# A change to a kernel

A Trainium2 kernel in raw Bass for eight cores. Each change is traced through the code before it is run; then its result is given, and at the end why.

## The inputs

From the reference program:

~~~python
kernel_name = 'mk_seq_postln_d1_jaxref_2048_bb01e1'
def setup_inputs(seed: int = 0):
    np.random.seed(seed)
    _w = jnp.asarray
    def _L0_attn_setup():
        import jax, jax.numpy as jnp
        import numpy as np
        D_MODEL = 2048
        N_HEADS = 16
        HEAD_DIM = D_MODEL // N_HEADS
        WINDOW = 256
        G = 16
        LN_EPS = 1e-05
        def _sparse_mask(T, dtype=jnp.float32):
            i = jnp.arange(T)[:, None]
            j = jnp.arange(T)[None, :]
            band = (j <= i) & (j >= i - WINDOW + 1)
            neg = jnp.array(-jnp.inf, dtype)
            mask = jnp.full((G + T, G + T), neg, dtype)
            mask = mask.at[:G, :].set(0.0)
            mask = mask.at[:, :G].set(0.0)
            mask = mask.at[G:, G:].set(jnp.where(band, jnp.array(0.0, dtype), neg))
            return mask
        key = jax.random.key(seed)
        ks = jax.random.split(key, 6)
        B, T, D = (2, 2048, D_MODEL)
        s = 1.0 / np.sqrt(D)
        return {'x': jax.random.normal(ks[0], (B, T, D), jnp.float32), 'global_tokens': jax.random.normal(ks[1], (1, G, D), jnp.float32) * 0.02, 'ln_scale': jnp.ones((D,), jnp.float32), 'ln_bias': jnp.zeros((D,), jnp.float32), 'Wq': jax.random.normal(ks[2], (D, D), jnp.float32) * s, 'Wk': jax.random.normal(ks[3], (D, D), jnp.float32) * s, 'Wv': jax.random.normal(ks[4], (D, D), jnp.float32) * s, 'Wo': jax.random.normal(ks[5], (D, D), jnp.float32) * s}
    _L0_attn_in = _L0_attn_setup()
    def _L0_ffn_setup():
        import jax, jax.numpy as jnp
        import numpy as np
        DIM = 2048
        HID = 5632
        ZERO_POINT = 128.0
        def _qlinear(x, wq, scale):
            W = (wq.astype(jnp.float32) - ZERO_POINT) * scale[:, None]
            return jnp.einsum('bsd,hd->bsh', x, W)
        key = jax.random.key(seed)
        ks = jax.random.split(key, 7)
        B, S = (4, 2048)
        sg = jax.random.uniform(ks[1], (HID,)) * (0.02 / np.sqrt(DIM)) + 0.0001
        su = jax.random.uniform(ks[3], (HID,)) * (0.02 / np.sqrt(DIM)) + 0.0001
        sd = jax.random.uniform(ks[5], (DIM,)) * (0.02 / np.sqrt(HID)) + 0.0001
        return {'x': jax.random.normal(ks[0], (B, S, DIM), dtype=jnp.float32), 'wq_gate': jax.random.randint(ks[2], (HID, DIM), 0, 256, dtype=jnp.int32), 's_gate': sg, 'wq_up': jax.random.randint(ks[4], (HID, DIM), 0, 256, dtype=jnp.int32), 's_up': su, 'wq_down': jax.random.randint(ks[6], (DIM, HID), 0, 256, dtype=jnp.int32), 's_down': sd}
    _L0_ffn_in = _L0_ffn_setup()
    _d = {
        "L0_attn_x": _L0_attn_in["x"],
        "L0_attn_global_tokens": _L0_attn_in["global_tokens"],
        "L0_attn_ln_scale": _L0_attn_in["ln_scale"],
        "L0_attn_ln_bias": _L0_attn_in["ln_bias"],
        "L0_attn_Wq": _L0_attn_in["Wq"],
        "L0_attn_Wk": _L0_attn_in["Wk"],
        "L0_attn_Wv": _L0_attn_in["Wv"],
        "L0_attn_Wo": _L0_attn_in["Wo"],
        "L0_ffn_wq_gate": _L0_ffn_in["wq_gate"],
        "L0_ffn_s_gate": _L0_ffn_in["s_gate"],
        "L0_ffn_wq_up": _L0_ffn_in["wq_up"],
        "L0_ffn_s_up": _L0_ffn_in["s_up"],
        "L0_ffn_wq_down": _L0_ffn_in["wq_down"],
        "L0_ffn_s_down": _L0_ffn_in["s_down"],
    }
    _x0 = _d["L0_attn_x"]
    _d["L0_attn_x"] = jax.random.normal(jax.random.fold_in(jax.random.key(seed), 1), (8, 2048, 2048), dtype=_x0.dtype)
    del _x0
    return _d
~~~

## The kernel

This version passes the check below. Parts that the changes do not touch are left out, as marked.

~~~python
import numpy as np
import ml_dtypes
import concourse.bass as bass
import concourse.mybir as mybir
from concourse.bass_utils import run_bass_kernel_spmd
F32 = mybir.dt.float32
BF16 = mybir.dt.bfloat16
I32 = mybir.dt.int32
AX = mybir.AxisListType
AF = mybir.ActivationFunctionType
ALU = mybir.AluOpType
bfdt = ml_dtypes.bfloat16
D = 2048
T = 2048
NH = 16
HD = 128
G = 16
HID = 5632
NHB = HID // 128
NCK = NHB // 4
WIN = 256
NT = T // 128
NB = T // 512
ND = D // 128
EPS = 1e-5
QSCALE = float(HD) ** -0.5
NEG = -1.0e30
KB = 1024
SW = 400
class Sem:
    def __init__(self, nc, name):
        self.g = nc.semaphore(name)
        self.h = self.g.__enter__()
        self.n = 0
    @property
    def tok(self):
        return (self, self.n)
class Queues:
    def __init__(self, done):
        self.done = done
        self.q = {w: [] for w in ("pe", "dve", "act", "sp", "pool")}
        self.seen = {}
    def _need(self, who, toks):
        need = []
        for tk in toks:
            if tk is not None and tk[1] > self.seen.get((who, tk[0]), 0):
                self.seen[(who, tk[0])] = tk[1]
                need.append(tk)
        return need
    def op(self, who, fn, *toks, inc=True):
        need = self._need(who, toks)
        sem = self.done[who] if inc else None
        if sem is not None:
            sem.n += 1
        self.q[who].append((need, fn, sem, 1))
        return (sem, sem.n) if sem is not None else None
    def dma(self, who, sem, out, in_, *toks):
        need = self._need(who, toks)
        sem.n += 16
        self.q[who].append((need, lambda e: e.dma_start(out=out, in_=in_), sem, 16))
        return (sem, sem.n)
    def wait(self, who, *toks):
        self.q[who].append((self._need(who, toks), None, None, 0))
    def emit(self, blk):
        for who, put in (("pe", blk.tensor), ("dve", blk.vector), ("act", blk.scalar),
                         ("sp", blk.sync), ("pool", blk.gpsimd)):
            def body(e, items=self.q[who]):
                for need, fn, sem, k in items:
                    for s, n in need:
                        e.wait_ge(s.h, n)
                    if fn is not None:
                        ins = fn(e)
                        if sem is not None:
                            ins.then_inc(sem.h, k)
            put(body)
def build_nc():
    nc = bass.Bass("TRN2", target_bir_lowering=False)
    x_in = nc.dram_tensor("x", [T, D], F32, kind="ExternalInput").ap()
    g_in = nc.dram_tensor("g", [128, ND * G], F32, kind="ExternalInput").ap()
    lnw_in = nc.dram_tensor("lnw", [128, ND], F32, kind="ExternalInput").ap()
    lnb_in = nc.dram_tensor("lnb", [128, ND], F32, kind="ExternalInput").ap()
    wq_in = nc.dram_tensor("wq", [NH, 128, D], F32, kind="ExternalInput").ap()
    wk_in = nc.dram_tensor("wk", [NH, 128, D], F32, kind="ExternalInput").ap()
    wv_in = nc.dram_tensor("wv", [NH // 2, 128, ND * 256], F32, kind="ExternalInput").ap()
    wo_in = nc.dram_tensor("wo", [4, 128, ND * 512], F32, kind="ExternalInput").ap()
    wg_in = nc.dram_tensor("wg", [NHB, 128, D], I32, kind="ExternalInput").ap()
    wu_in = nc.dram_tensor("wu", [NHB, 128, D], I32, kind="ExternalInput").ap()
    wd_in = nc.dram_tensor("wd", [4, NCK, 128, 2048], I32, kind="ExternalInput").ap()
    sg_in = nc.dram_tensor("sgv", [128, NHB], F32, kind="ExternalInput").ap()
    su_in = nc.dram_tensor("suv", [128, NHB], F32, kind="ExternalInput").ap()
    sd_in = nc.dram_tensor("sdv", [128, D], F32, kind="ExternalInput").ap()
    id_in = nc.dram_tensor("ident", [128, 128], BF16, kind="ExternalInput").ap()
    mk_in = nc.dram_tensor("mask", [128, 256], F32, kind="ExternalInput").ap()
    out_dram = nc.dram_tensor("out", [T, D], F32, kind="ExternalOutput").ap()
    r2_dram = nc.dram_tensor("r2sp", [T, D], F32, kind="Internal").ap()
    ao_dram = nc.dram_tensor("aosp", [NH, 128, T], BF16, kind="Internal").ap()
    v2_dram = nc.dram_tensor("v2sp", [4, 8, 128, 512], F32, kind="Internal").ap()
    def sems(name, n):
        return [Sem(nc, "%s%d" % (name, i)) for i in range(n)]
    s_c = sems("s_c", 4)
    s_g = Sem(nc, "s_g")
    s_sd = Sem(nc, "s_sd")
    s_x = sems("s_x", 4)
    s_wqk = sems("s_wqk", 4)
    s_wv = Sem(nc, "s_wv")
    s_ao = sems("s_ao", 2)
    s_wos = sems("s_wos", 4)
    s_aob = sems("s_aob", 4)
    s_xr = sems("s_xr", 2)
    s_r2s = sems("s_r2s", 2)
    s_gu = sems("s_gu", 3)
    s_wd = sems("s_wd", 10)
    s_v2s = sems("s_v2s", 8)
    s_v2l = sems("s_v2l", 2)
    s_r2l = sems("s_r2l", 2)
    s_r2b = sems("s_r2b", 8)
    s_out = sems("s_out", 2)
    Q = Queues({"pe": Sem(nc, "s_pe"), "dve": Sem(nc, "s_dve"), "act": Sem(nc, "s_act"),
                "sp": None, "pool": Sem(nc, "s_pool")})
    op, dma = Q.op, Q.dma
    from contextlib import ExitStack
    outer = ExitStack()
    def sba(name, cols, dt):
        return outer.enter_context(nc.sbuf_tensor(name, [128, cols], dt))
    ident = sba("identt", 128, BF16)
    lnw = sba("lnwt", ND, F32)
    lnb = sba("lnbt", ND, F32)
# ... lines 128 to 131 left out
    pb = [outer.enter_context(nc.psum_tensor("pb%d" % i, [128, 512], F32)) for i in range(8)]
    base = (nc.sbuf_base + 63) // 64 * 64
    def at(name, cols, dt, off):
        return nc.alloc_sbuf_tensor_at(name, [128, cols], dt, offset=base + off)
    X2, HM, GU, WD, TP, SD = 0, 64 * KB, 152 * KB, 176 * KB, 192 * KB, 196 * KB
    xnfm = at("xnfmt", ND * T, BF16, X2)
    xt = [at("xt%d" % i, D, F32, HM + 8 * KB * i) for i in range(4)]
    n1 = [at("n1t%d" % i, D, BF16, HM + 32 * KB + 4 * KB * i) for i in range(8)]
    wqk = [at("wqkt%d" % i, D, BF16, HM + 64 * KB + 4 * KB * i) for i in range(4)]
    wvt = at("wvt", ND * 256, BF16, WD + 8 * KB)
    qb = [at("qbt%d" % i, T, BF16, GU + (16 - 16 * i) * KB) for i in range(2)]
    kb = [at("kbt%d" % i, T, BF16, GU + (20 - 16 * i) * KB) for i in range(2)]
    vb = [at("vbt%d" % i, NT * 256, BF16, (WD, GU + 8 * KB)[i]) for i in range(2)]
    A0 = HM + 80 * KB
    sm = [at("smx%d" % i, SW, F32, A0 + 1600 * i) for i in range(3)]
    pt = [at("ptt%d" % i, 512, BF16, A0 + 4800 + 1024 * i) for i in range(3)]
    A1 = TP
    pn = [at("pnt%d" % i, 512, BF16, A1 + 1024 * i) for i in range(3)]
    aostg = [at("aostg%d" % i, 512, BF16, A1 + 3072 + 1024 * i) for i in range(2)]
    vg = [at("vgt%d" % i, 256, BF16, A1 + 5120 + 512 * i) for i in range(2)]
    kg = [at("kgt%d" % i, G, BF16, A1 + 6144 + 64 * i) for i in range(2)]
    rsum = [at("rsumt%d" % i, 4, F32, A1 + 6272 + 32 * i) for i in range(3)]
    mask = at("maskt", 256, F32, A1 + 6400)
    g_fm = at("g_fmt", ND * G, BF16, A1 + 7424)
    xn2 = [at("xn2t%d" % p, ND * 1024, BF16, X2 + 32 * KB * p) for p in range(2)]
    hmid = at("hmidt", NHB * 1024, BF16, HM)
    woT = at("woTt", 4 * ND * 512, BF16, HM)
    aob = [at("aobt%d" % i, NH * 256, BF16, o) for i, o in enumerate(
        (HM + 64 * KB, HM + 72 * KB, X2 + 56 * KB, HM + 80 * KB))]
    gut = [(at("wgt%d" % i, D, BF16, GU + 8 * KB * i),
            at("wut%d" % i, D, BF16, GU + 8 * KB * i + 4 * KB)) for i in range(3)]
    n2t = [at("n2t%d" % i, D, BF16, SD + 4 * KB * i) for i in range(2)]
    wdt = [at("wdt%d" % i, D, BF16, WD + 4 * KB * i) for i in range(4)]
    wdt += [at("wdx%d" % i, D, BF16, GU + 4 * KB * i) for i in range(6)]
    v1t = [at("v1t%d" % i, D, F32, WD + 8 * KB * i) for i in range(2)]
# ... lines 167 to 172 left out
    def stat_slot(i):
        o = i * 32
        return dict(st=smt[:, o:o + 24], ag=smt[:, o + 24:o + 26], mean=smt[:, o + 24:o + 25],
                    var=smt[:, o + 25:o + 26], sq=smt[:, o + 26:o + 27],
                    rstd=smt[:, o + 27:o + 28], blk=lambda k: smt[:, o + 6 * k:o + 6 * k + 6])
    def rstd_of(sl, *toks):
        t1 = op("dve", lambda e: e.bn_aggr(sl["ag"], sl["st"]), *toks)
        t2 = op("act", lambda e: e.activation(sl["sq"], sl["var"], AF.Sqrt,
                                              bias=epsv[:, 0:1]), t1)
        return op("dve", lambda e: e.reciprocal(sl["rstd"], sl["sq"]), t2)
    def rstd_exp_ln(sl, *toks):
        t1 = op("dve", lambda e: e.bn_aggr(sl["ag"], sl["st"]), *toks)
        t2 = op("act", lambda e: e.activation(sl["sq"], sl["var"], AF.Ln, bias=epsv[:, 0:1]), t1,
                t_eps)
        return op("act", lambda e: e.activation(sl["rstd"], sl["sq"], AF.Exp, scale=-0.5), t2)
    t_id = dma("act", s_c[0], ident[:, :], id_in[:, :])
    dma("act", s_c[1], lnw[:, :], lnw_in[:, :])
    t_ln = dma("act", s_c[1], lnb[:, :], lnb_in[:, :])
    t_mask = dma("act", s_c[2], mask[:, :], mk_in[:, :])
    t_eps = op("dve", lambda e: e.memset(epsv[:, :], EPS))
    for b in pn + vg:
        t_zero = op("dve", lambda e, b=b: e.memset(b[:, :], 0.0))
    t_x1 = {}
    t_n1 = {}
    t_n1free = {}
    t_wqk = {}
    t_wqkfree = {}
    t_wv = {}
    t_wvfree = {}
    def load_x1(tt):
        t_x1[tt] = dma("sp", s_x[tt % 4], xt[tt % 4][:, :], x_in[tt * 128:(tt + 1) * 128, :],
                       t_n1.get(tt - 4))
    def wslot(h, q):
        return 2 * (h % 2) + q
    def load_wqk(h, *toks):
        for q, src in ((0, wk_in), (1, wq_in)):
            s = wslot(h, q)
            t_wqk[(h, q)] = dma("pool", s_wqk[s], wqk[s][:, :], src[h],
                                t_wqkfree.get((h - 2, q)), *toks)
    def load_wv(j):
        t_wv[j] = dma("pool", s_wv, wvt[:, :], wv_in[j], t_wvfree.get(j - 1))
    for tt in range(4):
        load_x1(tt)
    t_g = dma("pool", s_g, g_fm[:, :], g_in[:, :])
    load_wqk(0, t_x1[2])
    load_wv(0)
    bfree = {}
    t_rstd1 = {}
    def ln1_stats(tt):
        sl = stat_slot(tt % 4)
        for e4 in range(4):
            t1 = op("dve", lambda e, e4=e4: e.bn_stats(
                sl["blk"](e4), xt[tt % 4][:, e4 * 512:(e4 + 1) * 512]), t_x1[tt])
        t_rstd1[tt] = rstd_exp_ln(sl, t1)
    def ln1_norm(tt):
        sl = stat_slot(tt % 4)
        t_n1[tt] = op("dve", lambda e: e.tensor_scalar(
            n1[tt % 8][:, :], xt[tt % 4][:, :], sl["mean"], sl["rstd"], ALU.subtract, ALU.mult),
            t_rstd1[tt], t_n1free.get(tt - 8))
        if tt + 4 < NT:
            load_x1(tt + 4)
    t_xn = {}
    trb = {k: pb[k][:, :].bitcast(BF16) for k in (2, 3, 4, 5, 6, 7)}
    def transposed(tiles, banks):
        n = len(tiles)
        per = 4 // n
        w = n * 128
        for g in range(ND // per):
            k, who = banks[g % len(banks)]
            def f(e, g=g, k=k):
                for m in range(per):
                    for i, tt in enumerate(tiles):
                        c = g * per + m
                        o = (m * n + i) * 128
                        ins = e.transpose(trb[k][:, o:o + 128],
                                          n1[tt % 8][:, c * 128:(c + 1) * 128], ident[:, :])
                return ins
            t1 = op("pe", f, t_id, *[t_n1[tt] for tt in tiles], bfree.get(k))
            for tt in tiles:
                t_n1free[tt] = t1
            for m in range(per):
                c = g * per + m
                dst = xnfm[:, c * T + tiles[0] * 128:c * T + tiles[0] * 128 + w]
                src = trb[k][:, m * w:(m + 1) * w]
                if who == "act":
                    t2 = op("act", lambda e, c=c, dst=dst, src=src: e.activation(
                        dst, src, AF.Identity, scale=lnw[:, c:c + 1], bias=lnb[:, c:c + 1]),
                        t1, t_ln)
                else:
                    t2 = op("dve", lambda e, c=c, dst=dst, src=src: e.tensor_scalar(
                        dst, src, lnw[:, c:c + 1], lnb[:, c:c + 1], ALU.mult, ALU.add), t1, t_ln)
            bfree[k] = t2
            t_xn.setdefault(tiles[0] // 4, {})[who] = t2
            yield 4
    t_kq = {}
    t_kg = {}
    t_v = {}
    t_vg = {}
    t_s = {}
    t_pv = {}
    npj = [0]
    def pj_bank():
        npj[0] += 1
        return (0, 1)[npj[0] % 2]
    def proj_kq(h, q, b):
        w = wqk[wslot(h, q)]
        bank = pj_bank()
        dst = (kb, qb)[q][h % 2]
        for dc in range(ND):
            t1 = op("pe", lambda e, dc=dc: e.matmul(
                pb[bank][:, :], w[:, dc * 128:(dc + 1) * 128],
                xnfm[:, dc * T + b * 512:dc * T + (b + 1) * 512],
                start=(dc == 0), stop=(dc == ND - 1)),
                t_wqk[(h, q)], *t_xn[b].values(), bfree.get(bank), inc=(dc == ND - 1))
            if dc < ND - 1:
                yield 2
        t_wqkfree[(h, q)] = t1
        bfree[bank] = t_kq[(h, q, b)] = op("act", lambda e: e.activation(
            dst[:, b * 512:(b + 1) * 512], pb[bank][:, :], AF.Copy,
            scale=QSCALE if q else 1.0), t1, t_s.get((h - 2, NT - 1)))
        yield 2
    def proj_kg(h):
        w = wqk[wslot(h, 0)]
        bank = pj_bank()
        def f(e):
            for dc in range(ND):
                ins = e.matmul(pb[bank][:, 0:G], w[:, dc * 128:(dc + 1) * 128],
                               g_fm[:, dc * G:(dc + 1) * G], start=(dc == 0), stop=(dc == ND - 1))
            return ins
        t1 = op("pe", f, t_wqk[(h, 0)], t_g, bfree.get(bank))
        bfree[bank] = t_kg[h] = op("act", lambda e: e.copy(kg[h % 2][:, :], pb[bank][:, 0:G]),
                                   t1, t_s.get((h - 2, NT - 1)))
        yield 2
    def proj_v(j, tt, who):
        bank = pj_bank()
        dst = vb[j % 2]
        for dc in range(ND):
            t1 = op("pe", lambda e, dc=dc: e.matmul(
                pb[bank][:, 0:256], xnfm[:, dc * T + tt * 128:dc * T + (tt + 1) * 128],
                wvt[:, dc * 256:(dc + 1) * 256], start=(dc == 0), stop=(dc == ND - 1)),
                t_wv[j], *t_xn[tt // 4].values(), bfree.get(bank), inc=(dc == ND - 1))
            if dc < ND - 1:
                yield 1
        t_wvfree[j] = t1
        out = dst[:, tt * 256:(tt + 1) * 256]
        if who == "act":
            t2 = op("act", lambda e: e.copy(out, pb[bank][:, 0:256]), t1,
                    t_pv.get((2 * j - 3, NT - 1)))
        else:
            t2 = op("dve", lambda e: e.tensor_copy(out, pb[bank][:, 0:256]), t1,
                    t_pv.get((2 * j - 3, NT - 1)))
        bfree[bank] = t_v[(j, tt)] = t2
        yield 1
    def proj_vg(j):
        bank = pj_bank()
        def f(e):
            for dc in range(ND):
                ins = e.matmul(pb[bank][0:G, 0:256], g_fm[:, dc * G:(dc + 1) * G],
                               wvt[:, dc * 256:(dc + 1) * 256], start=(dc == 0), stop=(dc == ND - 1))
            return ins
        t1 = op("pe", f, t_wv[j], t_g, bfree.get(bank))
        t_wvfree[j] = t1
        bfree[bank] = t_vg[j] = op("dve", lambda e: e.tensor_copy(vg[j % 2][0:G, :], pb[bank][0:G, 0:256]),
                                   t1, t_zero, t_pv.get((2 * j - 3, NT - 1)))
        yield 16
    t_exp = {}
    t_p = {}
    t_t = {}
    t_pt = {}
    t_ao = {}
    units = []
    def lo_of(t):
        return max(2 - t, 0) * 128
    def u_scores(u):
        h, t = units[u]
        lo, par, bank = lo_of(t), h % 2, 2 + u % 2
        def f(e):
            e.matmul(pb[bank][:, lo:384], qb[par][:, t * 128:(t + 1) * 128],
                     kb[par][:, (t - 2) * 128 + lo:(t + 1) * 128], start=True, stop=True)
            return e.matmul(pb[bank][:, 384:SW], qb[par][:, t * 128:(t + 1) * 128], kg[par][:, :],
                            start=True, stop=True)
        t1 = op("pe", f, t_kq[(h, 0, t // 4)], t_kq[(h, 1, t // 4)], t_kg[h], bfree.get(bank))
        t_s[(h, t)] = t1
        s, r = sm[u % 3], rsum[u % 3]
        if lo == 0:
            edge = pb[bank][:, :].rearrange("p (a k) -> p a k", a=2)[:, :, 0:128]
            mk = mask[:, :].rearrange("p (a k) -> p a k", a=2)
        else:
            edge = pb[bank][:, 256:384]
            mk = mask[:, 128:256]
        t2 = op("dve", lambda e: e.tensor_tensor(edge, edge, mk, ALU.add), t1, t_mask)
        t3 = op("dve", lambda e: e.tensor_reduce(r[:, 0:1], pb[bank][:, lo:SW], AX.X, ALU.max,
                                                 negate=True), t2, t_exp.get(u - 3))
        bfree[bank] = t_exp[u] = op("act", lambda e: e.activation(
            s[:, lo:SW], pb[bank][:, lo:SW], AF.Exp, bias=r[:, 0:1], scale=1.0,
            accum_out=r[:, 1:2]), t3, t_p.get(u - 3))
    def u_norm(u):
        h, t = units[u]
        lo = lo_of(t)
        s, r = sm[u % 3], rsum[u % 3]
        t1 = op("dve", lambda e: e.reciprocal(r[:, 2:3], r[:, 1:2]), t_exp[u])
        t_p[u] = op("dve", lambda e: e.tensor_scalar(
            pn[u % 3][:, lo:SW], s[:, lo:SW], r[:, 2:3], None, ALU.mult), t1, t_zero, t_t.get(u - 3))
    def u_trans(u):
        h, t = units[u]
        lo, k = lo_of(t), 4 if h == 0 else 4 + 2 * (u % 2)
        def f(e):
            for j in range(lo // 128, 4):
                ins = e.transpose(trb[k][:, j * 128:(j + 1) * 128],
                                  pn[u % 3][:, j * 128:(j + 1) * 128], ident[:, :])
            return ins
        t_t[u] = op("pe", f, t_p[u], bfree.get(k))
        bfree[k] = t_pt[u] = op("act", lambda e: e.copy(pt[u % 3][:, lo:512], trb[k][:, lo:512]),
                     t_t[u], t_pv.get(units[u - 3]) if u >= 3 else None)
    def u_pv(u):
        h, t = units[u]
        lo, j, o = lo_of(t), h // 2, (h % 2) * 128
        k = 5 if h == 0 else 5 + 2 * ((u // 4) % 2)
        def f(e):
            for c in range(lo // 128, 4):
                if c < 3:
                    kt = t - 2 + c
                    w = vb[j % 2][:, kt * 256 + o:kt * 256 + o + 128]
                else:
                    w = vg[j % 2][:, o:o + 128]
                ins = e.matmul(pb[k][:, (t % 4) * 128:(t % 4 + 1) * 128], w,
                               pt[u % 3][:, c * 128:(c + 1) * 128], start=(c == lo // 128), stop=(c == 3))
            return ins
        t_pv[(h, t)] = op("pe", f, t_pt[u], t_v[(j, t)], t_vg[j], bfree.get(k))
        if t % 4 == 3:
            b = (h * 4 + t // 4)
            bfree[k] = op("dve", lambda e: e.tensor_copy(aostg[b % 2][:, :], pb[k][:, :]),
                          t_pv[(h, t)], t_ao.get(b - 2))
            t_ao[b] = dma("sp", s_ao[b % 2], ao_dram[h][:, (t // 4) * 512:(t // 4 + 1) * 512],
                          aostg[b % 2][:, :], bfree[k])
    def draw(stream, weight):
        while weight > 0:
            w = next(stream, None)
            if w is None:
                return
            weight -= w
    def step(unit, stream, weight):
        u = None
        if unit is not None:
            units.append(unit)
            u = len(units) - 1
            u_scores(u)
            nstep[0] = u
        else:
            nstep[0] += 1
        n = nstep[0]
        if 0 <= n - 1 < len(units):
            u_norm(n - 1)
        draw(stream, weight / 3)
        if 0 <= n - 2 < len(units):
            u_trans(n - 2)
        draw(stream, weight / 3)
        if 0 <= n - 3 < len(units):
            u_pv(n - 3)
        draw(stream, weight / 3)
    nstep = [0]
    def chain(*gens):
        for g in gens:
            for w in g:
                yield w
    def weave(main, side, every):
        have = 0
        for w in main:
            have += w
            yield w
            if have >= every:
                have -= every
                x = next(side, None)
                if x is not None:
                    yield x
        for x in side:
            yield x
    def kq(h, b):
        return chain(proj_kq(h, 0, b), proj_kq(h, 1, b))
    def vt(j, tiles, who):
        return chain(*[proj_v(j, tt, who) for tt in tiles])
    BIG = 1 << 30
    AA = ((6, "act"), (7, "act"))
    AD = ((6, "act"), (7, "dve"))
    def run(*gens):
        draw(chain(*gens), BIG)
    def ln1_next():
        tt = lnq[0]
        lnq[0] += 1
        if tt + 1 < NT:
            ln1_stats(tt + 1)
        ln1_norm(tt)
    lnq = [0]
    ln1_stats(0)
    for tt in range(4):
        ln1_next()
        run(transposed([tt], AA))
    load_wqk(1, t_x1[6])
    ln1_next()
    run(proj_kg(0), kq(0, 0))
    ln1_next()
    run(proj_vg(0), vt(0, range(0, 2), "act"), transposed([4, 5], AD))
    ln1_next()
    run(vt(0, range(2, 4), "act"))
    ln1_next()
    run(transposed([6, 7], AD))
    ln1_next()
    run(kq(0, 1))
    ln1_next()
    st = weave(vt(0, range(4, 8), "act"), transposed([8, 9], AD), 8)
    run(st)
    ln1_next()
    run(proj_kg(1), kq(1, 0))
    ln1_next()
    st = weave(kq(1, 1), transposed([10, 11], AD), 8)
    for t in range(0, 4):
        step((0, t), st, 16)
    run(st)
    ln1_next()
    st = chain(kq(0, 2), vt(0, range(8, 12), "act"))
    for t in range(4, 6):
        step((0, t), st, 16)
    ln1_next()
    for t in range(6, 8):
        step((0, t), st, 16)
    run(weave(st, transposed([12, 13], AD), 8))
    ln1_next()
    ln1_next()
    st = weave(kq(1, 2), transposed([14, 15], AD), 8)
    for t in range(8, 12):
        step((0, t), st, 16)
    run(st)
    st = chain(kq(0, 3), vt(0, range(12, 16), "act"), kq(1, 3))
    draw(st, 96)
    for t in range(12, 16):
        step((0, t), st, 24)
    draw(st, BIG)
    t_xt_done = t_n1[NT - 1]
    t_n1_done = t_n1free[NT - 1]
    t_wo = [None] * 4
    def load_wo(i):
        sl, ch = i // 4, i % 4
        c0 = ch * ND * 128
        t_wo[sl] = dma("pool", s_wos[sl],
                       woT[:, sl * ND * 512 + c0:sl * ND * 512 + c0 + ND * 128],
                       wo_in[sl][:, c0:c0 + ND * 128], t_xt_done, t_n1_done)
# ... lines 519 to 521 left out
    AOB = (0, 1, 2, 3, 0, 1, 3, 0)
# ... lines 523 to 526 left out
    def load_aob(b):
        t_aob[b] = dma("sp", s_aob[AOB[b]],
                       aob[AOB[b]][:, :].rearrange("p (h k) -> p h k", h=NH),
                       ao_dram[:, :, b * 256:(b + 1) * 256].rearrange("h p k -> p h k"),
                       *[t_aofree[i] for i in range(b) if AOB[i] == AOB[b]], t_ao[4 * (NH - 1) + b // 2],
                       (t_proj_done if b else t_wqkfree[(NH - 2, 1)]),
                       *(t_attn if AOB[b] == 3 else ()))
    def load_x(tt):
        t_x[tt] = dma("sp", s_xr[tt % 2], v1t[tt % 2][:, :],
                      x_in[tt * 128:(tt + 1) * 128, :], t_r2.get(tt - 2),
                      t_wvfree[NH // 2 - 1], t_pv[(NH - 3, NT - 1)])
    order = iter([(h, t) for h in range(1, NH) for t in range(NT)])
    for h in range(2, NH):
        j = h // 2
        for b in range(NB):
            v = []
            if h == 2:
                v = [vt(1, range(4 * b, 4 * b + 4), "dve")]
            elif h % 2 == 0:
                v = [vt(j, range(8 + 2 * b, 10 + 2 * b), "dve")]
            elif j + 1 < NH // 2:
                v = [vt(j + 1, range(2 * b, 2 * b + 2), "dve")]
            head = [proj_kg(h)] if b == 0 else []
            if b == 0:
                gens = head + [kq(h, b)] + v
            else:
                gens = head + v + [kq(h, b)]
            if h == 2 and b == 0:
                gens.append(proj_vg(1))
            if h % 2 == 1 and j + 1 < NH // 2 and b == NB - 1:
                gens.append(proj_vg(j + 1))
            weight = 64 + (64 if h == 2 else 32 if v else 0)
            st = chain(*gens)
            i = (h - 2) * NB + b
            n = 5 if i % 4 == 1 and i < 48 else 4
            draw(st, 12)
            for _ in range(n):
                step(next(order), st, (weight - 12) / n)
            if h == NH - 1 and b == 2:
                load_aob(0)
                load_x(0)
                load_x(1)
            draw(st, BIG)
            if i % 3 == 2 and i // 3 < 16:
                load_wo(i // 3)
        if h % 2 == 0 and j + 1 < NH // 2:
            load_wv(j + 1)
        if h + 2 < NH:
            load_wqk(h + 2)
    t_proj_done = (Q.done["pe"], Q.done["pe"].n)
    t_sd = [None]
    t_gul = {}
    t_guw = {}
# ... lines 580 to 583 left out
    def load_gu(p, hb, *toks):
        s = hb % 3
        dma("pool", s_gu[s], gut[s][0][:, :], wg_in[hb], t_attn[0], *toks)
        t_gul[(p, hb)] = dma("pool", s_gu[s], gut[s][1][:, :], wu_in[hb])
    def center(tile, *toks):
        return op("dve", lambda e: e.tensor_scalar(tile[:, :], tile[:, :], -128.0, None,
                                                   ALU.add), *toks)
    def center_gu(p, hb):
        center(gut[hb % 3][0], t_gul[(p, hb)])
        t_guw[(p, hb)] = center(gut[hb % 3][1])
    t_n2 = {}
    t_n2free = {}
    t_xn2 = {}
    trv = [trb[6], trb[7]]
    def transpose_quarter(tt, b):
        p, tl = tt // 8, tt % 8
        bank = 6 + b % 2
        def f(e):
            for k in range(4):
                c = 4 * b + k
                ins = e.transpose(trv[bank - 6][:, k * 128:(k + 1) * 128],
                                  n2t[tt % 2][:, c * 128:(c + 1) * 128], ident[:, :])
            return ins
        t1 = op("pe", f, t_n2[tt], bfree.get(bank))
        t_n2free[tt] = t1
        dst = xn2[p][:, :].rearrange("p (c k) -> p c k", c=ND)
        bfree[bank] = t_xn2[tt] = op("act", lambda e: e.copy(
            dst[:, 4 * b:4 * b + 4, tl * 128:(tl + 1) * 128],
            trv[bank - 6][:, 0:512].rearrange("p (c k) -> p c k", c=4)), t1)
    def wo_tile(tt):
# ... lines 614 to 616 left out
        for e4 in range(4):
            bank = e4 % (2 if tt == 0 else 4)
            for hc in range(NH):
                t1 = op("pe", lambda e, e4=e4, bank=bank, hc=hc: e.matmul(
                    pb[bank][:, :],
                    aob[AOB[b]][:, hc * 256 + half * 128:hc * 256 + half * 128 + 128],
# ... lines 623 to 676 left out
                def f(e, gu=gu, bank=bank, tc=tc):
                    for dc in range(ND):
                        ins = e.matmul(pb[bank][:, :], w[gu][:, dc * 128:(dc + 1) * 128],
                                       xn2[p][:, dc * 1024 + tc * 512:dc * 1024 + tc * 512 + 512],
                                       start=(dc == 0), stop=(dc == ND - 1))
                    return ins
# ... lines 683 to 701 left out
    def gate_up(p, hook):
        for hb in range(NHB):
            hook(hb)
            gate_up_block(p, hb)
# ... lines 706 to 708 left out
    def nwd(p):
        return 4 if p == 0 else 10
    def load_wd(p, k, *toks):
        b = k % nwd(p)
        t_wdl[(p, k)] = dma("pool", s_wd[b], wdt[b][:, :], wd_in[k // NCK, k % NCK], *toks)
    def center_wd(p, k):
        t_wdw[(p, k)] = center(wdt[k % nwd(p)], t_wdl[(p, k)])
    def down_mm(p, k, ti, first, last, *toks):
        def f(e):
            for j in range(4):
                hb = (k % NCK) * 4 + j
                ins = e.matmul(pb[ti][:, :],
                               hmid[:, hb * 1024 + ti * 128:hb * 1024 + (ti + 1) * 128],
                               wdt[k % nwd(p)][:, j * 512:(j + 1) * 512],
                               start=(first and j == 0), stop=(last and j == 3))
            return ins
        return op("pe", f, t_wdw[(p, k)], *toks)
    def after_chunk(p, k, t1, tail_hook):
        t_dn[(p, k)] = t1
        n = nwd(p)
        if k + n < 4 * NCK:
            load_wd(p, k + n, t1)
        tail_hook(k)
        if k + 2 < 4 * NCK:
            center_wd(p, k + 2)
# ... lines 734 to 752 left out
    def ln3_load(ti):
        s = ti % 2
        last = [t_v2s[(e, j)] for e in range(3, 4) for j in range(8)] if ti < 2 else []
        a = dma("sp", s_v2l[s], v2at[s][:, :].rearrange("p (e k) -> p e k", e=4),
                v2_dram[:, ti].rearrange("e p k -> p e k"),
                t_v2s[(0, ti)], t_v2s[(1, ti)], t_v2s[(2, ti)], t_v2s[(3, ti)],
                t_lnst.get(ti - 2), *last)
        b = dma("sp", s_r2l[s], r2at[s][:, :], r2_dram[ti * 128:(ti + 1) * 128, :],
                t_r2[ti], t_lnst.get(ti - 2))
        t_lnld[ti] = (a, b)
# ... lines 763 to 766 left out
        t1 = op("dve", lambda e: e.tensor_tensor(v[:, :], v[:, :], r2at[s][:, :], ALU.add),
                *t_lnld[ti])
# ... lines 769 to 783 left out
        def evac(e4, ti, t1):
            s = ti % 2
            vs = v2bt[ti][:, e4 * 512:(e4 + 1) * 512]
            bfree[ti] = op("dve", lambda e: e.tensor_tensor(
                silt[s][:, :], pb[ti][:, :], sd_bc[:, e4 * 512:(e4 + 1) * 512], ALU.mult),
                t1, sil_free.get(s))
            who = "pool" if e4 < 3 else "dve"
            t_add[ti] = sil_free[s] = op(who, lambda e: e.tensor_tensor(vs, vs, silt[s][:, :], ALU.add),
                                         bfree[ti], t_res[ti])
        def stats(e4, ti):
            sl = stat_slot(ti)
            t_st[ti] = op("dve", lambda e: e.bn_stats(
                sl["blk"](e4), v2bt[ti][:, e4 * 512:(e4 + 1) * 512]), t_add[ti])
        def finish_tile(ti):
            sl = stat_slot(ti)
            v = v2bt[ti]
            t3 = rstd_of(sl, t_st[ti])
            n = 4 if ti == 7 else 1
            w = D // n
            for q in range(n):
                part = v[:, q * w:(q + 1) * w]
                t4 = op("dve", lambda e, part=part: e.tensor_scalar(
                    part, part, sl["mean"], sl["rstd"], ALU.subtract, ALU.mult), t3)
                dma(("sp", "act")[q % 2], s_out[(ti + q) % 2],
                    out_dram[(8 + ti) * 128:(9 + ti) * 128, q * w:(q + 1) * w], part, t4)
# ... lines 809 to 830 left out
    def hook_a(hb):
        if hb == 1:
            for b in range(4):
                transpose_quarter(NT - 1, b)
            t_sd[0] = dma("sp", s_sd, sd_bc[:, :], sd_in[:, :], t_n2free[NT - 1], t_n2free[NT - 2])
        if hb == NHB - 1:
            for k in range(4):
                load_wd(0, k, t_r2[NT - 1], t_r2[NT - 2])
            center_wd(0, 0)
            center_wd(0, 1)
    gate_up(0, hook_a)
    def hook_d(k):
        if k == 4 * NCK - 10:
            for hb in range(3):
                load_gu(1, hb, t_gu[(0, NHB - 1)])
        if k == 4 * NCK - 3:
            center_gu(1, 0)
            center_gu(1, 1)
# ... lines 849 to 851 left out
    def hook_b(hb):
        if hb >= 3 and hb % 5 == 3 and hb // 5 < 8:
            ti = hb // 5
            ln3_tile(ti)
            if ti + 2 < 8:
                ln3_load(ti + 2)
        if hb == NHB - 1:
            for k in range(4):
                load_wd(1, k, t_dn[(0, 4 * NCK - 1)])
# ... lines 861 to 871 left out
def host_prepare(L0_attn_x, L0_attn_global_tokens, L0_attn_ln_scale, L0_attn_ln_bias,
                 L0_attn_Wq, L0_attn_Wk, L0_attn_Wv, L0_attn_Wo,
                 L0_ffn_wq_gate, L0_ffn_s_gate, L0_ffn_wq_up, L0_ffn_s_up,
                 L0_ffn_wq_down, L0_ffn_s_down):
    ac = np.ascontiguousarray
    x = np.asarray(L0_attn_x, dtype=np.float32)
    g = ac(np.asarray(L0_attn_global_tokens, np.float32).reshape(G, ND, 128)
           .transpose(2, 1, 0).reshape(128, ND * G))
    lnw = ac(np.asarray(L0_attn_ln_scale, np.float32).reshape(ND, 128).T)
    lnb = ac(np.asarray(L0_attn_ln_bias, np.float32).reshape(ND, 128).T)
    def warr(w, nslice, csz):
        return ac(np.asarray(w, np.float32).T.reshape(ND, 128, nslice, csz)
                  .transpose(2, 1, 0, 3).reshape(nslice, 128, ND * csz))
    def warr_i(w, nslice, csz):
        return ac(np.asarray(w, np.int32).T.reshape(ND, 128, nslice, csz)
                  .transpose(2, 1, 0, 3).reshape(nslice, 128, ND * csz).astype(np.int32))
    wq = warr(L0_attn_Wq, NH, HD)
    wk = warr(L0_attn_Wk, NH, HD)
    wv = warr(L0_attn_Wv, NH // 2, 256)
    wo = warr(L0_attn_Wo, 4, 512)
    wg = warr_i(L0_ffn_wq_gate, NHB, 128)
    wu = warr_i(L0_ffn_wq_up, NHB, 128)
    wd = ac(np.asarray(L0_ffn_wq_down, np.int32).T.reshape(NCK, 4, 128, 4, 512)
            .transpose(3, 0, 2, 1, 4).reshape(4, NCK, 128, 2048))
    sg = ac(np.asarray(L0_ffn_s_gate, np.float32).reshape(NHB, 128).T)
    su = ac(np.asarray(L0_ffn_s_up, np.float32).reshape(NHB, 128).T)
    sd = ac(np.broadcast_to(np.asarray(L0_ffn_s_down, np.float32).reshape(1, D), (128, D)))
    ident = np.eye(128, dtype=bfdt)
    row = np.arange(128)[:, None]
    col = np.arange(128)[None, :]
    mask = np.concatenate([np.where(col > row, 0.0, NEG), np.where(col <= row, 0.0, NEG)],
                          axis=1).astype(np.float32)
    shared = dict(g=g, lnw=lnw, lnb=lnb, wq=wq, wk=wk, wv=wv, wo=wo,
                  wg=wg, wu=wu, wd=wd, sgv=sg, suv=su, sdv=sd,
                  ident=ident, mask=mask)
    in_maps = []
    for core in range(8):
        m = dict(shared)
        m["x"] = ac(x[core])
        in_maps.append(m)
    return in_maps
_NC_CACHE = {}
def kernel(**inputs):
    in_maps = host_prepare(**inputs)
    if "nc" not in _NC_CACHE:
        _NC_CACHE["nc"] = build_nc()
    nc = _NC_CACHE["nc"]
    res = run_bass_kernel_spmd(nc, in_maps, core_ids=list(range(8)))
    out = np.stack([np.asarray(res.results[i]["out"]) for i in range(8)], axis=0)
    return out.astype(np.float32)
~~~

## The check

Each version is built for the chip and then run in the instruction-level simulator with its race detector on. The run must end, and the outputs must be finite and agree with the reference within bounds. A version can fail by a data race, a semaphore race, a deadlock, NaN or inf, wrong values, a read of memory that it has not written, or a refusal by the build. The simulator fills memory that was never written with NaN and refuses most reads of bytes that still belong to an earlier tile.

## Change 1, to the kernel above

~~~diff
--- before.py
+++ after.py
@@ -6,6 +6,7 @@
 F32 = mybir.dt.float32
 BF16 = mybir.dt.bfloat16
 I32 = mybir.dt.int32
+I16 = mybir.dt.int16
 AX = mybir.AxisListType
 AF = mybir.ActivationFunctionType
 ALU = mybir.AluOpType
@@ -91,6 +92,7 @@
     sd_in = nc.dram_tensor("sdv", [128, D], F32, kind="ExternalInput").ap()
     id_in = nc.dram_tensor("ident", [128, 128], BF16, kind="ExternalInput").ap()
     mk_in = nc.dram_tensor("mask", [128, 256], F32, kind="ExternalInput").ap()
+    ms_in = nc.dram_tensor("msplit", [128, 256], BF16, kind="ExternalInput").ap()
     out_dram = nc.dram_tensor("out", [T, D], F32, kind="ExternalOutput").ap()
     r2_dram = nc.dram_tensor("r2sp", [T, D], F32, kind="Internal").ap()
     ao_dram = nc.dram_tensor("aosp", [NH, 128, T], BF16, kind="Internal").ap()
@@ -146,9 +148,13 @@
     sm = [at("smx%d" % i, SW, F32, A0 + 1600 * i) for i in range(3)]
     pt = [at("ptt%d" % i, 512, BF16, A0 + 4800 + 1024 * i) for i in range(3)]
     A1 = TP
-    pn = [at("pnt%d" % i, 512, BF16, A1 + 1024 * i) for i in range(3)]
+    pn = [at("pnt%d" % i, 256, BF16, A1 + 512 * i) for i in range(3)]
+    pg = [at("pgt%d" % i, 128, BF16, A1 + 1536 + 256 * i) for i in range(2)]
+    zg = at("zgt", 256, BF16, A1 + 2048)
+    msplit = at("msplitt", 256, BF16, A1 + 2560)
     aostg = [at("aostg%d" % i, 512, BF16, A1 + 3072 + 1024 * i) for i in range(2)]
-    vg = [at("vgt%d" % i, 256, BF16, A1 + 5120 + 512 * i) for i in range(2)]
+    vg = [[at("vgt%d" % (4 * i + k), 256, BF16, A1 + 8192 + 512 * (4 * i + k)) for k in range(4)]
+          for i in range(2)]
     kg = [at("kgt%d" % i, G, BF16, A1 + 6144 + 64 * i) for i in range(2)]
     rsum = [at("rsumt%d" % i, 4, F32, A1 + 6272 + 32 * i) for i in range(3)]
     mask = at("maskt", 256, F32, A1 + 6400)
@@ -190,7 +196,8 @@
     t_ln = dma("act", s_c[1], lnb[:, :], lnb_in[:, :])
     t_mask = dma("act", s_c[2], mask[:, :], mk_in[:, :])
     t_eps = op("dve", lambda e: e.memset(epsv[:, :], EPS))
-    for b in pn + vg:
+    t_msplit = dma("act", s_c[2], msplit[:, :], ms_in[:, :])
+    for b in pg + pt + vg[0] + vg[1] + [zg]:
         t_zero = op("dve", lambda e, b=b: e.memset(b[:, :], 0.0))
     t_x1 = {}
     t_n1 = {}
@@ -323,18 +330,40 @@
                     t_pv.get((2 * j - 3, NT - 1)))
         bfree[bank] = t_v[(j, tt)] = t2
         yield 1
+    t_vgz = {}
     def proj_vg(j):
         bank = pj_bank()
         def f(e):
-            for dc in range(ND):
-                ins = e.matmul(pb[bank][0:G, 0:256], g_fm[:, dc * G:(dc + 1) * G],
-                               wvt[:, dc * 256:(dc + 1) * 256], start=(dc == 0), stop=(dc == ND - 1))
+            for i in range(2):
+                for dc in range(ND):
+                    ins = e.matmul(pb[bank][:, i * G:(i + 1) * G],
+                                   wvt[:, dc * 256 + i * 128:dc * 256 + (i + 1) * 128],
+                                   g_fm[:, dc * G:(dc + 1) * G], start=(dc == 0), stop=(dc == ND - 1))
             return ins
         t1 = op("pe", f, t_wv[j], t_g, bfree.get(bank))
         t_wvfree[j] = t1
-        bfree[bank] = t_vg[j] = op("dve", lambda e: e.tensor_copy(vg[j % 2][0:G, :], pb[bank][0:G, 0:256]),
-                                   t1, t_zero, t_pv.get((2 * j - 3, NT - 1)))
-        yield 16
+        z = zg[:, :].rearrange("p (i u k) -> p i u k", i=2, u=4)
+        for u in range(4):
+            t2 = op("act", lambda e, u=u: e.copy(
+                z[:, :, u, 0:G], pb[bank][:, 0:2 * G].rearrange("p (i k) -> p i k", i=2)),
+                t1, t_zero, t_vg.get(j - 1))
+        bfree[bank] = t_vgz[j] = t2
+        yield 4
+    def turn_vg(j):
+        bank = pj_bank()
+        dst = pb[bank][:, :].bitcast(BF16)
+        def f(e):
+            for i in range(2):
+                ins = e.transpose(dst[:, i * 128:(i + 1) * 128], zg[:, i * 128:(i + 1) * 128],
+                                  ident[:, :])
+            return ins
+        t1 = op("pe", f, t_vgz[j], bfree.get(bank))
+        for u in range(4):
+            t2 = op("act", lambda e, u=u: e.copy(
+                vg[j % 2][u][32 * u:32 * u + G, :], dst[32 * u:32 * u + G, 0:256]),
+                t1, t_zero, t_pv.get((2 * j - 3, NT - 1)))
+        bfree[bank] = t_vg[j] = t2
+        yield 1
     t_exp = {}
     t_p = {}
     t_t = {}
@@ -342,25 +371,26 @@
     t_ao = {}
     units = []
     def lo_of(t):
-        return max(2 - t, 0) * 128
+        return 256 if t == 0 else 128
     def u_scores(u):
         h, t = units[u]
         lo, par, bank = lo_of(t), h % 2, 2 + u % 2
+        s0 = max(2 - t, 0) * 128
         def f(e):
-            e.matmul(pb[bank][:, lo:384], qb[par][:, t * 128:(t + 1) * 128],
-                     kb[par][:, (t - 2) * 128 + lo:(t + 1) * 128], start=True, stop=True)
+            e.matmul(pb[bank][:, s0:384], qb[par][:, t * 128:(t + 1) * 128],
+                     kb[par][:, (t - 2) * 128 + s0:(t + 1) * 128], start=True, stop=True)
             return e.matmul(pb[bank][:, 384:SW], qb[par][:, t * 128:(t + 1) * 128], kg[par][:, :],
                             start=True, stop=True)
         t1 = op("pe", f, t_kq[(h, 0, t // 4)], t_kq[(h, 1, t // 4)], t_kg[h], bfree.get(bank))
         t_s[(h, t)] = t1
         s, r = sm[u % 3], rsum[u % 3]
-        if lo == 0:
-            edge = pb[bank][:, :].rearrange("p (a k) -> p a k", a=2)[:, :, 0:128]
-            mk = mask[:, :].rearrange("p (a k) -> p a k", a=2)
+        own = pb[bank][:, 256:384]
+        if t >= 2:
+            t2 = op("dve", lambda e: e.copy_predicated(
+                own, mask[:, 0:128].bitcast(I32), pb[bank][:, 0:128]), t1, t_mask)
         else:
-            edge = pb[bank][:, 256:384]
-            mk = mask[:, 128:256]
-        t2 = op("dve", lambda e: e.tensor_tensor(edge, edge, mk, ALU.add), t1, t_mask)
+            t2 = op("dve", lambda e: e.tensor_tensor(own, own, mask[:, 128:256], ALU.add),
+                    t1, t_mask)
         t3 = op("dve", lambda e: e.tensor_reduce(r[:, 0:1], pb[bank][:, lo:SW], AX.X, ALU.max,
                                                  negate=True), t2, t_exp.get(u - 3))
         bfree[bank] = t_exp[u] = op("act", lambda e: e.activation(
@@ -371,32 +401,49 @@
         lo = lo_of(t)
         s, r = sm[u % 3], rsum[u % 3]
         t1 = op("dve", lambda e: e.reciprocal(r[:, 2:3], r[:, 1:2]), t_exp[u])
+        op("dve", lambda e: e.tensor_scalar(
+            pn[u % 3][:, lo - 128:256], s[:, lo:384], r[:, 2:3], None, ALU.mult),
+            t1, t_t.get(u - 3))
         t_p[u] = op("dve", lambda e: e.tensor_scalar(
-            pn[u % 3][:, lo:SW], s[:, lo:SW], r[:, 2:3], None, ALU.mult), t1, t_zero, t_t.get(u - 3))
+            pg[u // 4 % 2][:, 32 * (u % 4):32 * (u % 4) + G], s[:, 384:SW], r[:, 2:3], None,
+            ALU.mult), t_zero, t_t.get(u // 4 * 4 - 5))
     def u_trans(u):
         h, t = units[u]
         lo, k = lo_of(t), 4 if h == 0 else 4 + 2 * (u % 2)
+        end = 384 if u % 4 == 3 else 256
+        p = pt[u % 3]
         def f(e):
-            for j in range(lo // 128, 4):
-                ins = e.transpose(trb[k][:, j * 128:(j + 1) * 128],
-                                  pn[u % 3][:, j * 128:(j + 1) * 128], ident[:, :])
+            ins = e.transpose(trb[k][:, 0:128], pn[u % 3][:, 128:256], ident[:, :])
+            if t > 0:
+                ins = e.transpose(trb[k][:, 128:256], pn[u % 3][:, 0:128], ident[:, :])
+            if end == 384:
+                ins = e.transpose(trb[k][:, 256:384], pg[u // 4 % 2][:, :], ident[:, :])
             return ins
+        free = t_pv.get(units[u - 3]) if u >= 3 else None
         t_t[u] = op("pe", f, t_p[u], bfree.get(k))
-        bfree[k] = t_pt[u] = op("act", lambda e: e.copy(pt[u % 3][:, lo:512], trb[k][:, lo:512]),
-                     t_t[u], t_pv.get(units[u - 3]) if u >= 3 else None)
+        t1 = op("dve", lambda e: e.copy_predicated(
+            p[:, 0:256].rearrange("p (a k) -> p a k", a=2),
+            msplit[:, :].rearrange("p (a k) -> p a k", a=2).bitcast(I16),
+            trb[k][:, 0:128].unsqueeze(1).broadcast_to([128, 2, 128])), t_t[u], free, t_msplit, t_zero)
+        if t > 0:
+            t1 = op("act", lambda e: e.copy(p[:, 256:end + 128], trb[k][:, 128:end]), t1, free)
+        bfree[k] = t_pt[u] = t1
     def u_pv(u):
         h, t = units[u]
-        lo, j, o = lo_of(t), h // 2, (h % 2) * 128
+        j, o = h // 2, (h % 2) * 128
         k = 5 if h == 0 else 5 + 2 * ((u // 4) % 2)
+        p = pt[u % 3]
         def f(e):
-            for c in range(lo // 128, 4):
-                if c < 3:
-                    kt = t - 2 + c
-                    w = vb[j % 2][:, kt * 256 + o:kt * 256 + o + 128]
-                else:
-                    w = vg[j % 2][:, o:o + 128]
-                ins = e.matmul(pb[k][:, (t % 4) * 128:(t % 4 + 1) * 128], w,
-                               pt[u % 3][:, c * 128:(c + 1) * 128], start=(c == lo // 128), stop=(c == 3))
+            ps = pb[k][:, (t % 4) * 128:(t % 4 + 1) * 128]
+            for kt, c in ((t - 2, 0), (t - 1, 2), (t, 1)):
+                if kt >= 0:
+                    ins = e.matmul(ps, vb[j % 2][:, kt * 256 + o:kt * 256 + o + 128],
+                                   p[:, c * 128:(c + 1) * 128],
+                                   start=(kt == max(t - 2, 0)), stop=False)
+            if t % 4 == 3:
+                for i in range(4):
+                    ins = e.matmul(pb[k][:, i * 128:(i + 1) * 128], vg[j % 2][i][:, o:o + 128],
+                                   p[:, 384:512], start=False, stop=True)
             return ins
         t_pv[(h, t)] = op("pe", f, t_pt[u], t_v[(j, t)], t_vg[j], bfree.get(k))
         if t % 4 == 3:
@@ -471,7 +518,7 @@
     ln1_next()
     run(proj_kg(0), kq(0, 0))
     ln1_next()
-    run(proj_vg(0), vt(0, range(0, 2), "act"), transposed([4, 5], AD))
+    run(proj_vg(0), vt(0, range(0, 2), "act"), turn_vg(0), transposed([4, 5], AD))
     ln1_next()
     run(vt(0, range(2, 4), "act"))
     ln1_next()
@@ -552,9 +599,9 @@
             else:
                 gens = head + v + [kq(h, b)]
             if h == 2 and b == 0:
-                gens.append(proj_vg(1))
+                gens = [proj_vg(1)] + gens + [turn_vg(1)]
             if h % 2 == 1 and j + 1 < NH // 2 and b == NB - 1:
-                gens.append(proj_vg(j + 1))
+                gens = [proj_vg(j + 1)] + gens + [turn_vg(j + 1)]
             weight = 64 + (64 if h == 2 else 32 if v else 0)
             st = chain(*gens)
             i = (h - 2) * NB + b
@@ -899,11 +946,13 @@
     ident = np.eye(128, dtype=bfdt)
     row = np.arange(128)[:, None]
     col = np.arange(128)[None, :]
-    mask = np.concatenate([np.where(col > row, 0.0, NEG), np.where(col <= row, 0.0, NEG)],
+    mask = np.concatenate([np.where(col > row, 1.0, 0.0), np.where(col <= row, 0.0, NEG)],
                           axis=1).astype(np.float32)
+    msplit = np.concatenate([np.where(col < row, 1.0, 0.0), np.where(col >= row, 1.0, 0.0)],
+                            axis=1).astype(bfdt)
     shared = dict(g=g, lnw=lnw, lnb=lnb, wq=wq, wk=wk, wv=wv, wo=wo,
                   wg=wg, wu=wu, wd=wd, sgv=sg, suv=su, sdv=sd,
-                  ident=ident, mask=mask)
+                  ident=ident, mask=mask, msplit=msplit)
     in_maps = []
     for core in range(8):
         m = dict(shared)
~~~

### Trace

**Step 1. The hunks, in order.**
- Imports: `I16` is added. A DRAM input `msplit` [128,256] BF16 is added.
- Buffers: `pn` narrows to 256 columns, `pg` (2), `zg` and `msplit` are new, and `vg` becomes 2×4 tiles at A1+8192.
- Start: `t_msplit` is a second DMA on `s_c[2]`. The memset list becomes `pg + pt + vg[0] + vg[1] + [zg]`.
- `proj_vg` builds the transposed global V in `zg`, and `turn_vg` transposes it into `vg[j % 2][u]`.
- `u_scores`: `lo_of` changes, and `copy_predicated` folds block t-2 into the own block.
- `u_norm` writes `pn` and `pg`. `u_trans` splits by `msplit` into `pt`.
- `u_pv` leaves groups open and adds four global matmuls when t%4 == 3.
- In the `gens` lists, scheduling places `proj_vg` first and `turn_vg` last. The host makes the mask a predicate and adds `msplit`.

**Step 2. Do the new tiles overlap?** From A1: `pn` takes 0–1536, `pg` to 2048, `zg` to 2560, `msplit` to 3072, where `aostg` begins. `g_fm` ends at 7424+512 = 7936. `vg` takes 8192–12288, which is 200–204 KiB. Only `n2t[1]` (SD+4 KiB) and `sd_bc` are known there. Both belong to the later phase, and the sum already ended at 204 KiB. The write of `n2t[1]` sits in `wo_tile`, whose deciding lines are left out. No collision follows from the printed lines.

**Step 3. Who increments `s_c[2]`, and who waits?** `t_mask = dma("act", s_c[2], mask...)` gives token (s_c[2], 16). The new `t_msplit = dma("act", s_c[2], msplit...)` gives (s_c[2], 32). The second DMA carries no token, so the ACT queue issues it straight after the first. Both are in flight together.

The first consumer is `u_scores(0)`, with h=0, t=0. Its `tensor_tensor(own, own, mask[:, 128:256])` waits on `t1, t_mask`. In `_need`, the DVE has seen nothing on `s_c[2]`, so `wait_ge(s_c[2], 16)` is emitted. The wait for 32 comes only at `u_trans(0)`, later in the DVE queue.

Does anything order the two DMAs before that wait? `t1` is a PE token reached through `t_kq`, `t_kg` and the projections, none of which depends on `s_c[2]`. Sharing the ACT queue gives no completion order: the Trainium skill (DMA: Bandwidth & Descriptors) states that completion is not FIFO per issuing engine, and that with two DMAs on one semaphore a wait for the first count can pass on the second's increments. The neighbouring pair `lnw`/`lnb` on `s_c[1]` differs, because only the final count `t_ln` = 32 is waited for. So the wait for 16 can be met by increments of `msplit` while `mask` has not landed. This is a semaphore race.

**Step 4. The scores.** For t=0, s0=256 and lo=256; the triangle mask is added and exp runs over 256:400. For t=1, s0=lo=128. For t=2, s0=0 and lo=128; `copy_predicated` puts block t-2 into own where column > row. Its one data input is PSUM and its mask is SBUF, so one PSUM tensor input is used, and the output is 4-byte F32. The 1.0 bits are nonzero as I32. The window t-2 needs column > row, which matches.

**Step 5. `pn`, `pg` and `pt`.** `s[:, lo:384]` fills `pn[lo-128:256]`. The `pg` write at group m waits on `t_t` of 4m-5, the last reader of that slot. For u=8 this is unit 3, which transposed `pg[0]`. In `u_trans`, `msplit` half 0 keeps query < key (block t-2) and half 1 keeps the rest. Unselected elements of `pt` stay at the memset zero, covered by `t_zero`. The ACT copy from the same PSUM bank waits for the DVE token `t1`, so the two readers do not collide. At u=3, `p[:, 256:512]` receives `trb[:, 128:384]`, as the PV columns expect.

**Step 6. Global V.** Are unwritten rows read? `zg` is zeroed, then columns i·128+32u+0..15 are filled. After the transposes, rows 32u..32u+15 go to `vg[j%2][u]`, whose other rows are zeroed. `zg` reuse waits for `t_vg.get(j - 1)`, and `vg` reuse waits for `t_pv(2j-3, 15)`. Within `proj_vg`, the second group's start clears bits only after the first group has closed. These accesses hold.

**Step 7. Do the open PV groups survive in one bank?** Units t=0..3 share `pb[k]`, at columns 0, 128, 256 and 384. Each unit issues its first matmul with `start=(kt == max(t - 2, 0))`. At t=3 the start at columns 384:512 clears the written bits of the whole 2 KiB bank on all four quadrants; the Trainium skill (PSUM — Partial Sum Buffer) states that region. The trailing matmuls at i=0, 1, 2 then use `start=False` onto clear bits and overwrite the local sums. Only i=3 still has its bits set and adds. Three of every four query tiles would keep only their global-token contribution. This is a second fault.

**Step 8. Scheduling.** `t_vg[0]` is set before the first `u_pv`. `turn_vg(1)` runs within h=2, b=0, while the units being issued still belong to h=1. `draw(st, BIG)` completes it before any unit that needs `t_vg[1]`. The waits point backwards in issue order, so no cycle appears.

**Step 9. Weighing.** Two faults stand. The overwrite of step 7 is certain in arithmetic. The race of step 3 is present on every schedule, because nothing orders the two increment sources before the first mask wait, and the detector meets it at the first attention unit. The forecast is a semaphore race on `s_c[2]`, with the fault of step 7 as the alternative if the detector treats the two DMAs as ordered.

Verdict before the run: it fails with a semaphore race (chance of passing: 4 in 100).

### Result

The version failed with a semaphore race.

~~~text
SemaphoreRace: DVE (I-18360) waits for semaphore $102 s_c2 >= 16, which can be met by Activation (I-23433) (incremented it to 16) and also by Activation (I-23434) (incremented it to 32): on hardware the wait may pass after either.
~~~

## Why change 1 failed

Another version passed the same check. Against the failing version:

~~~diff
--- before.py
+++ after.py
@@ -99,7 +99,7 @@
     v2_dram = nc.dram_tensor("v2sp", [4, 8, 128, 512], F32, kind="Internal").ap()
     def sems(name, n):
         return [Sem(nc, "%s%d" % (name, i)) for i in range(n)]
-    s_c = sems("s_c", 4)
+    s_c = sems("s_c", 5)
     s_g = Sem(nc, "s_g")
     s_sd = Sem(nc, "s_sd")
     s_x = sems("s_x", 4)
@@ -196,7 +196,7 @@
     t_ln = dma("act", s_c[1], lnb[:, :], lnb_in[:, :])
     t_mask = dma("act", s_c[2], mask[:, :], mk_in[:, :])
     t_eps = op("dve", lambda e: e.memset(epsv[:, :], EPS))
-    t_msplit = dma("act", s_c[2], msplit[:, :], ms_in[:, :])
+    t_msplit = dma("act", s_c[4], msplit[:, :], ms_in[:, :])
     for b in pg + pt + vg[0] + vg[1] + [zg]:
         t_zero = op("dve", lambda e, b=b: e.memset(b[:, :], 0.0))
     t_x1 = {}
@@ -439,11 +439,11 @@
                 if kt >= 0:
                     ins = e.matmul(ps, vb[j % 2][:, kt * 256 + o:kt * 256 + o + 128],
                                    p[:, c * 128:(c + 1) * 128],
-                                   start=(kt == max(t - 2, 0)), stop=False)
+                                   start=(t % 4 == 0 and kt == max(t - 2, 0)), stop=False)
             if t % 4 == 3:
                 for i in range(4):
                     ins = e.matmul(pb[k][:, i * 128:(i + 1) * 128], vg[j % 2][i][:, o:o + 128],
-                                   p[:, 384:512], start=False, stop=True)
+                                   p[:, 384:512], start=False, stop=(i == 3))
             return ins
         t_pv[(h, t)] = op("pe", f, t_pt[u], t_v[(j, t)], t_vg[j], bfree.get(k))
         if t % 4 == 3:
@@ -599,9 +599,9 @@
             else:
                 gens = head + v + [kq(h, b)]
             if h == 2 and b == 0:
-                gens = [proj_vg(1)] + gens + [turn_vg(1)]
+                gens = [proj_vg(1)] + gens[:-1] + [turn_vg(1)] + gens[-1:]
             if h % 2 == 1 and j + 1 < NH // 2 and b == NB - 1:
-                gens = [proj_vg(j + 1)] + gens + [turn_vg(j + 1)]
+                gens = [proj_vg(j + 1)] + gens[:-1] + [turn_vg(j + 1)] + gens[-1:]
             weight = 64 + (64 if h == 2 else 32 if v else 0)
             st = chain(*gens)
             i = (h - 2) * NB + b
~~~

The deciding rule is in the message, and the Trainium skill's DMA page agrees: a wait must not be satisfiable by an increment other than the one it stands for. `t_mask = dma("act", s_c[2], ...)` yields 16. The added `t_msplit = dma("act", s_c[2], ...)` yields 32, carries no token, and so is issued without waiting for the first. The DVE's first need of the semaphore is `t_mask`, likely the `tensor_tensor` with `mask[:, 128:256]` of unit (0, 0), so `wait_ge` of 16 is emitted there. The wait for 32 comes only at `u_trans`. Either DMA's increments can bring the count to 16, as the message says of I-23433 and I-23434.

In the kernel before the change, `mask` was the only DMA printed on `s_c[2]`, so 16 was its full count. `lnw` and `lnb` do share `s_c[1]`, but only 32 is awaited there.

The repair grows the list to `sems("s_c", 5)` and moves `msplit` to `s_c[4]`, so each wait is for one DMA's full count. That is a cure and does not merely silence the check.

A chip is exposed too. The DMA page records two in-flight DMAs on one semaphore letting a wait pass over stale data. Here the first scores come long after both loads are issued, so a stale mask would be rare (not run).

The trace in hindsight. The forecast was right. Step 3 decided it: it named `s_c[2]`, the counts 16 and 32, and the missing order between the two DMAs, and the message confirms all three.



Step 7's second fault is real by the code and the PSUM page, though not run: at t=3 the start clears the bank's bits, and the global matmuls for i=0, 1, 2 overwrite, losing 12 of 16 tiles' local sums per head. The passing version does not have it, since `start=(t % 4 == 0 and kt == max(t - 2, 0))` clears only once per bank group.

Step 2 rested on left-out lines: the address of `sd_bc` and the write of `n2t[1]` are not printed. The result settles only the doubt of step 3.

To carry over. When a change adds a DMA to a semaphore that already carries one, check whether any wait uses the earlier, smaller count while both DMAs can be in flight; a wait for the full total, a separate semaphore, or an order that puts the later DMA after that wait or after the earlier DMA's completion makes the wait safe.
